# Reordering the handover from the query and key phase to attention, and the first two attention tiles, across the sync, tensor, scalar and vector queues

A Trainium2 kernel in raw Bass, reviewed for correctness before it was run.

## The reference

~~~python
import numpy as np
import jax
import jax.numpy as jnp
def _softmax(x, axis=-1):
    return jax.nn.softmax(x, axis=axis)
def _gelu(x):
    return jax.nn.gelu(x, approximate=True)
def _silu(x):
    return jax.nn.silu(x)
def _sigmoid(x):
    return jax.nn.sigmoid(x)
def _layernorm(x, axis=-1, eps=1e-05):
    m = jnp.mean(x, axis=axis, keepdims=True)
    v = jnp.var(x, axis=axis, keepdims=True)
    return (x - m) / jnp.sqrt(v + eps)
def _scatter_add(tgt, idx, src, axis=0):
    return tgt.at[idx].add(src)
def _segment_sum(src, seg, n):
    return jax.ops.segment_sum(src, seg, n)
kernel_name = 'mk_adj_preln_d2_adj_r2_f7a256'
def setup_inputs(seed: int=0):
    np.random.seed(seed)
    _w = jnp.asarray
    def _rec_inputs():
        import jax
        import jax.numpy as jnp
        _gk = jax.random.key(seed)
        x = 7.22e-05 + 1 * jax.random.normal(jax.random.fold_in(_gk, 1), (4096, 512), jnp.float32)
        _a = jax.random.bernoulli(jax.random.fold_in(_gk, 2), 0.00195312, (4096, 4096))
        _a = jnp.logical_or(_a, jnp.swapaxes(_a, -1, -2))
        _a = jnp.logical_or(_a, jnp.eye(4096, dtype=bool))
        _af = _a.astype(jnp.float32)
        adj = _af
        return (x, adj)
    x, adj = _rec_inputs()
    def _L0_gnn_setup():
        import jax, jax.numpy as jnp
        import numpy as np
        N = 4096
        D = 512
        key = jax.random.key(seed)
        ks = jax.random.split(key, 13)
        w_scale = 1.0 / np.sqrt(D)
        inp = {'query': jax.random.normal(ks[0], (N, D), dtype=jnp.float32), 'key': jax.random.normal(ks[1], (N, D), dtype=jnp.float32), 'value': jax.random.normal(ks[2], (N, D), dtype=jnp.float32), 'adj_matrix': jax.random.randint(ks[3], (N, N), 0, 2).astype(jnp.float32), 'Wq': jax.random.normal(ks[4], (D, D), dtype=jnp.float32) * w_scale, 'bq': jax.random.normal(ks[5], (D,), dtype=jnp.float32) * 0.01, 'Wk': jax.random.normal(ks[6], (D, D), dtype=jnp.float32) * w_scale, 'bk': jax.random.normal(ks[7], (D,), dtype=jnp.float32) * 0.01, 'Wv': jax.random.normal(ks[8], (D, D), dtype=jnp.float32) * w_scale, 'bv': jax.random.normal(ks[9], (D,), dtype=jnp.float32) * 0.01, 'Wm': jax.random.normal(ks[10], (D, D), dtype=jnp.float32) * w_scale, 'bm': jax.random.normal(ks[11], (D,), dtype=jnp.float32) * 0.01}
        return inp
    _L0_gnn_all = _L0_gnn_setup()
    _L0_gnn_in = {k: v for k, v in _L0_gnn_all.items() if k in ('key', 'value', 'Wq', 'bq', 'Wk', 'bk', 'Wv', 'bv', 'Wm', 'bm')}
    del _L0_gnn_all
    def _L1_gnn_setup():
        import jax, jax.numpy as jnp
        import numpy as np
        N = 4096
        IN_FEATURES = 512
        OUT_FEATURES = 512
        key = jax.random.key(seed)
        k_x, k_adj, k_w, k_b = jax.random.split(key, 4)
        x = jax.random.normal(k_x, (N, IN_FEATURES), dtype=jnp.float32)
        adj = jax.random.uniform(k_adj, (N, N), dtype=jnp.float32)
        stdv = 1.0 / np.sqrt(OUT_FEATURES)
        weight = jax.random.uniform(k_w, (IN_FEATURES, OUT_FEATURES), dtype=jnp.float32, minval=-stdv, maxval=stdv)
        bias = jax.random.uniform(k_b, (OUT_FEATURES,), dtype=jnp.float32, minval=-stdv, maxval=stdv)
        return {'x': x, 'adj': adj, 'weight': weight, 'bias': bias}
    _L1_gnn_all = _L1_gnn_setup()
    _L1_gnn_in = {k: v for k, v in _L1_gnn_all.items() if k in ('weight', 'bias')}
    del _L1_gnn_all
    return {'x': x, 'adj': adj, 'L0_gnn_key': _L0_gnn_in['key'], 'L0_gnn_value': _L0_gnn_in['value'], 'L0_gnn_Wq': _L0_gnn_in['Wq'], 'L0_gnn_bq': _L0_gnn_in['bq'], 'L0_gnn_Wk': _L0_gnn_in['Wk'], 'L0_gnn_bk': _L0_gnn_in['bk'], 'L0_gnn_Wv': _L0_gnn_in['Wv'], 'L0_gnn_bv': _L0_gnn_in['bv'], 'L0_gnn_Wm': _L0_gnn_in['Wm'], 'L0_gnn_bm': _L0_gnn_in['bm'], 'L1_gnn_weight': _L1_gnn_in['weight'], 'L1_gnn_bias': _L1_gnn_in['bias']}
def reference(x, adj, L0_gnn_key, L0_gnn_value, L0_gnn_Wq, L0_gnn_bq, L0_gnn_Wk, L0_gnn_bk, L0_gnn_Wv, L0_gnn_bv, L0_gnn_Wm, L0_gnn_bm, L1_gnn_weight, L1_gnn_bias):
    import jax
    import jax.numpy as jnp
    def _L0_gnn_ref(query, key, value, adj_matrix, Wq, bq, Wk, bk, Wv, bv, Wm, bm):
        import jax, jax.numpy as jnp
        import numpy as np
        N = 4096
        D = 512
        q = query @ Wq.T + bq
        k = key @ Wk.T + bk
        v = value @ Wv.T + bv
        scale = q.shape[0] ** 0.5
        scores = jnp.einsum('nd,md->nm', q, k) / scale
        adj_scores = scores * adj_matrix
        adj_scores = jnp.where(jnp.abs(adj_scores) < 1e-05, -1000000000.0, adj_scores)
        prob = jax.nn.softmax(adj_scores, axis=-1)
        x = jnp.einsum('nm,md->nd', prob, v)
        return x @ Wm.T + bm
    def _L1_gnn_ref(x, adj, weight, bias):
        import jax, jax.numpy as jnp
        import numpy as np
        N = 4096
        IN_FEATURES = 512
        OUT_FEATURES = 512
        support = jnp.matmul(x, weight)
        output = jnp.matmul(adj, support)
        return output + bias
    h = jnp.maximum(_layernorm(x, axis=-1), 0.0)
    x = x + _L0_gnn_ref(h, L0_gnn_key, L0_gnn_value, adj, L0_gnn_Wq, L0_gnn_bq, L0_gnn_Wk, L0_gnn_bk, L0_gnn_Wv, L0_gnn_bv, L0_gnn_Wm, L0_gnn_bm)
    h = jnp.maximum(_layernorm(x, axis=-1), 0.0)
    x = x + _L1_gnn_ref(h, adj, L1_gnn_weight, L1_gnn_bias)
    return x
_drawn_inputs = setup_inputs
def setup_inputs(seed=0):
    import zlib
    import numpy as np
    out = dict(_drawn_inputs(seed))
    spreads = {}
    factors = {'L0_gnn_bq': 64.0,
     'L0_gnn_bk': 64.0,
     'L0_gnn_bv': 5.008,
     'L0_gnn_bm': 4.352,
     'L1_gnn_bias': 8.0}
    for name, (base, spread) in spreads.items():
        noise = np.random.default_rng([zlib.crc32(name.encode()), seed]).standard_normal(out[name].shape)
        drawn = base * np.exp(spread * noise) if base else spread * noise
        out[name] = jnp.asarray(drawn.astype(out[name].dtype))
    for name, factor in factors.items():
        out[name] = (out[name] * factor).astype(out[name].dtype)
    return out
~~~

## The kernel before

This version passed the check below.

Parts that the change does not touch are left out, as marked.

~~~python
import concourse.bass as bass
from concourse import mybir
F32 = mybir.dt.float32
F16 = mybir.dt.float16
BF16 = mybir.dt.bfloat16
I32 = mybir.dt.int32
ALU = mybir.AluOpType
ACT = mybir.ActivationFunctionType
AX_X = mybir.AxisListType.X
AX_XY = mybir.AxisListType.XY
RMAX = bass.bass_isa.ReduceOp.max
RADD = bass.bass_isa.ReduceOp.add
P = 128
N = 4096
D = 512
DB = D // P
NT = N // P
GT = 4
NG = NT // GT
CH = N // D
HC = CH // 2
SC = N // HC
TG = NT // 4
KB = 1024
EPS = 1e-5
NEAR_ZERO = 1e-5
MASKED = -1e9
H_SCALE = 256.0
P_SHIFT = 9.0
TOP = 2.0 ** 14
SCORE_DIV = float(N) ** 0.5
EXPONENT_BITS = 0x7F800000
SUPPORT_SCALE = 1.0 / (H_SCALE * D)
# ... lines 34 to 46 left out
def program(nc, x, adj, key, value, wq, bq, wk, bk, wv, bv, wm, bm, w1, b1, out):
    from contextlib import ExitStack
    ctx = ExitStack()
    with ctx:
        def sb(name, shape, dt):
            return ctx.enter_context(nc.sbuf_tensor(name, shape, dt))
        def sem(name):
            return ctx.enter_context(nc.semaphore(name))
        q_scr = nc.dram_tensor("q_scr", (NT, P, 2 * DB * P), F16, kind="Internal").ap()
        w2_scr = nc.dram_tensor("w2_scr", (P, DB * 2 * D), F16, kind="Internal").ap()
        w1_scr = nc.dram_tensor("w1_scr", (P, DB * 2 * D), F16, kind="Internal").ap()
        o_scr = nc.dram_tensor("o_scr", (N, D), F32, kind="Internal").ap()
        x1_scr = nc.dram_tensor("x1_scr", (N, D), F32, kind="Internal").ap()
        KR = sb("key_region", [P, 16 * KB], F32)
        VR = sb("value_region", [P, 16 * KB], F32)
        R = sb("work_region", [P, 18 * KB], F32)
# ... lines 63 to 65 left out
        KT = view(KR, 0, 64, F16).rearrange("p (h a n) -> p h a n", h=2, a=DB)
        VV = view(VR, 0, 64, F16).rearrange("p (t h d) -> p t h d", h=2, d=D)
# ... lines 68 to 101 left out
        SUP = view(KR, 0, 64, F16).rearrange("p (t h d) -> p t h d", h=2, d=D)
# ... lines 103 to 139 left out
        PS = ctx.enter_context(nc.psum_tensor("ps", [P, 8, D], F32))
# ... lines 141 to 183 left out
        block = ctx.enter_context(nc.Block())
        def rows(t, n=1):
            return bass.ds(t * P, n * P)
        def group_rows(t, g):
# ... lines 188 to 194 left out
        VALUES_AFTER = {(0, n): n for n in range(1, NG - 1)}
# ... lines 196 to 232 left out
        def _(sp):
# ... lines 234 to 242 left out
            def group_loads(k, b):
                if not isinstance(k, int) or k >= 2:
                    sp.wait_ge(hT_made, GT * (k - 1))
                    sp.wait_ge(r_made, k - 1)
                if not isinstance(k, int) or k:
                    sp.dma_start(xg[b], group_rows(x, k)).then_inc(x_loaded[b], 16)
                if not isinstance(k, int) or k >= 2:
                    sp.wait_ge(key_scanned, k - 1)
                sp.dma_start(key32[:, bass.ds(k * GT, GT), :], group_rows(key, k)).then_inc(key_loaded[b], 16)
                wait_from(sp, value_scanned, k)
                sp.dma_start(value_scan, group_rows(value, k)).then_inc(vscan_in, 16)
            def store_queries(k):
                sp.wait_ge(q_hi, DB * (k + 1))
                sp.wait_ge(q_lo, DB * (k + 1))
                sp.dma_start(q_scr[bass.ds(k * GT, GT)].rearrange("s p m -> p s m"),
                             qst.rearrange("p s h a n -> p s (h a n)")).then_inc(q_stored, 16)
            group_loads(0, 0)
            group_loads(1, 1)
            sp.wait_ge(weight_product, 2 * DB + 2)
            sp.dma_start(w1_s, w1.rearrange("(a p) d -> p a d", p=P)).then_inc(w1_in, 16)
            group_loads(2, 0)
            with sp.Fori(1, NG // 2 - 1) as j:
                group_loads(2 * j + 1, 1)
                store_queries(2 * j - 2)
                group_loads(2 * j + 2, 0)
                store_queries(2 * j - 1)
            group_loads(NG - 1, 1)
            store_queries(NG - 4)
            store_queries(NG - 3)
            def load_values(g):
                sp.dma_start(value_homes[value_home(g)], group_rows(value, g)).then_inc(value_loaded[value_home(g)], 16)
            sp.wait_ge(value_scanned, NG)
            load_values(0)
            store_queries(NG - 2)
            for n, (home, staged, stored) in enumerate(((w2_scr, w2hl, w2_stored), (w1_scr, w1hl, w1_stored))):
                sp.wait_ge(weight_hi, n + 2)
                sp.wait_ge(weight_lo, n + 2)
                sp.dma_start(home, staged.rearrange("p a h d -> p (a h d)")).then_inc(stored, 16)
            sp.wait_ge(w2_stored, 16)
            load_values(1)
            sp.wait_ge(hT_made, NG * GT)
            sp.wait_ge(r_made, NG)
            sp.dma_start(tt[0], adj[rows(0), :]).then_inc(adj_in[0], 16)
            store_queries(NG - 1)
            sp.wait_ge(q_stored, 16 * NG)
            sp.wait_ge(w1_stored, 16)
            sp.dma_start(qT[0], q_scr[0].rearrange("p (h a n) -> p h a n", h=2, a=DB)).then_inc(q_in[0], 16)
            for g in range(2, NG):
                if g >= 4:
                    sp.wait_ge(value_hi, g - 2)
                    sp.wait_ge(value_lo, g - 2)
                load_values(g)
                if g == 3:
                    sp.wait_ge(q_product, NG * DB)
                    sp.dma_start(tt[1], adj[rows(1), :]).then_inc(adj_in[1], 16)
                    sp.dma_start(qT[1], q_scr[1].rearrange("p (h a n) -> p h a n", h=2, a=DB)).then_inc(q_in[1], 16)
            def store_context(t):
                sp.wait_ge(context_made, t + 1)
                sp.dma_start(o_scr[rows(t), :], o32).then_inc(context_stored, 16)
            def attention_loads(j, b):
                t = 2 * j + b
                sp.wait_ge(exp_made, HC * (t - 1))
                sp.dma_start(tt[b], adj[rows(t), :]).then_inc(adj_in[b], 16)
                sp.wait_ge(scores_full, CH * (t - 1))
                sp.dma_start(qT[b], q_scr[bass.ds(t, 1)].rearrange("o p (h a n) -> p (o h) a n", h=2, a=DB)).then_inc(q_in[b], 16)
            attention_loads(1, 0)
            with sp.Fori(1, NT // 2 - 1) as j:
# ... lines 310 to 316 left out
            def load_context(g):
                wait_from(sp, o_hi, g)
                wait_from(sp, o_lo, g)
                sp.dma_start(o_in, group_rows(o_scr, g)).then_inc(o_loaded, 16)
            sp.wait_ge(exp_made, HC * (NT - 1))
            sp.wait_ge(context_stored, 16 * (NT - 2))
            load_context(0)
            sp.dma_start(xs[0], group_rows(x, 0)).then_inc(x4_loaded[0], 16)
            sp.wait_ge(exp_made, HC * NT)
            sp.wait_ge(w2_stored, 16)
            sp.wait_ge(w1_stored, 16)
            sp.dma_start(w2p.rearrange("p a h d -> p (a h d)"), w2_scr).then_inc(proj_w_in, 16)
            sp.dma_start(w1p.rearrange("p a h d -> p (a h d)"), w1_scr).then_inc(proj_w_in, 16)
# ... lines 330 to 358 left out
            sp.wait_ge(h2_lo, NG - 1)
            sp.dma_start(tt[0], adj[rows(0), :]).then_inc(adj5_in[0], 16)
            store_x1(NG - 1)
            sp.wait_ge(support_full, NT)
            sp.dma_start(tt[1], adj[rows(1), :]).then_inc(adj5_in[1], 16)
            sp.wait_ge(x1b_stored, 16 * NG)
            for b in range(2):
                sp.dma_start(x1_in[b], x1_scr[rows(b), :]).then_inc(x1_loaded[b], 16)
            def store_out(t, b):
                sp.wait_ge(out_made, t + 1)
                sp.dma_start(out[rows(t), :], o_out[b]).then_inc(out_stored[b], 16)
            with sp.Fori(1, NT // 2) as j:
                for b in range(2):
                    t = 2 * j + b
                    sp.wait_ge(adj_rounded, t - 1)
                    sp.wait_ge(adj_compared, t - 1)
                    sp.dma_start(tt[b], adj[rows(t), :]).then_inc(adj5_in[b], 16)
                    store_out(t - 2, b)
                    sp.dma_start(x1_in[b], x1_scr[rows(t), :]).then_inc(x1_loaded[b], 16)
            for b in range(2):
                store_out(NT - 2 + b, b)
# ... lines 380 to 382 left out
            with sp.If(sp.value_load(flag[0:1, 0:1], min_val=0, max_val=1) > 0):
                def rest_traffic(t):
                    wait_from(sp, fix_stored, 16 * t)
                    sp.dma_start(tt[0], adj[rows(t), :]).then_inc(adj6_in, 16)
                    sp.dma_start(fix_in, out[rows(t), :]).then_inc(fix_loaded, 16)
                    sp.wait_ge(fix_made, t + 1)
                    sp.dma_start(out[rows(t), :], fix_out).then_inc(fix_stored, 16)
                rest_traffic(0)
                with sp.Fori(1, NT) as t:
# ... lines 392 to 394 left out
        def _(pool):
# ... lines 396 to 404 left out
            def query_step(a, g, d):
# ... lines 406 to 408 left out
                if d:
                    for o in range(DB):
                        pool.wait_ge(q_hi, DB * idx(d) + o + 1)
                        pool.tensor_tensor(qst[:, :, 1, o, :], q32[:, o % 2, :].rearrange("p (s n) -> p s n", s=GT),
                                           qst[:, :, 0, o, :], ALU.subtract).then_inc(q_lo, 1)
            pair = group_steps(query_step)
            with pool.Fori(1, NG // 2 - 1) as j:
# ... lines 416 to 418 left out
            def projection_step(a, g, d, e):
                if g:
# ... lines 421 to 424 left out
                    for s in range(GT):
                        pool.wait_ge(x1_made, GT * k + s + 1)
                        pool.tensor_tensor(x1b[:, s, :], xs[g[1]][:, s, :], b1_b, ALU.add).then_inc(x1b_made, 1)
                if a:
                    pool.wait_ge(x4_loaded[a[1]], 16 * a[0] + 16)
                    for s in range(GT):
                        pool.tensor_tensor(xs[a[1]][:, s, :], xs[a[1]][:, s, :], b2_b[:], ALU.add).then_inc(xb_made, 1)
            projection_steps(pool, projection_step)
            pool.wait_ge(misses_summed, 1)
            pool.partition_all_reduce(miss2[:, 1:2], miss2[:, 0:1], P, RADD).then_inc(misses_shared, 1)
        @block.tensor
        def _(pe):
# ... lines 437 to 478 left out
            def query_products(d):
                k = idx(d)
                pe.wait_ge(h_hi, GT * (k + 1))
                pe.wait_ge(h_lo, GT * (k + 1))
                if isinstance(k, int) and k == 0:
                    pe.wait_ge(weight_hi, 1)
                    pe.wait_ge(weight_lo, 1)
                for o in range(DB):
                    if not isinstance(k, int) or k:
                        pe.wait_ge(q32_made, DB * k + o - 3)
                    n = 0
                    for lh, rh in ((0, 0), (0, 1), (1, 0)):
# ... lines 491 to 495 left out
            def turn_x(g):
                k = idx(g)
                if not isinstance(k, int) or k:
                    pe.wait_ge(h_hi, GT * k)
                    pe.wait_ge(h_lo, GT * k)
                for s in range(GT):
                    pe.wait_ge(xn_made, GT * k + s + 1)
                    for a in range(DB):
                        last = pe.transpose(bank(s)[:, a * P:(a + 1) * P], xg[g[1]][:, s, a * P:(a + 1) * P], ident32[:])
                    last.then_inc(hT_made, 1)
            def query_step(a, g, d):
                if g:
                    turn_x(g)
                if d:
                    query_products(d)
            pair = group_steps(query_step)
            with pe.Fori(1, NG // 2 - 1) as j:
                pair(j)
            last_pair = NG // 2 - 1
            query_step((last_pair, 1), (last_pair, 0), (last_pair - 1, 1))
            query_step(None, (last_pair, 1), (last_pair, 0))
            def turn_keys(g):
                for t in range(GT * g, GT * g + GT):
                    if g >= 2:
                        pe.wait_ge(key_hi, t - 3)
                        pe.wait_ge(key_lo, t - 3)
                    for a in range(DB):
                        last = pe.transpose(key_bank(t)[:, a * P:(a + 1) * P], key32[:, t, a * P:(a + 1) * P], ident32[:])
                    last.then_inc(keyT_made, 1)
            pe.wait_ge(key_scanned, NG)
            pe.wait_ge(h_hi, NG * GT)
            pe.wait_ge(h_lo, NG * GT)
            turn_keys(0)
            query_products((last_pair, 1))
            pe.wait_ge(q32_made, NG * DB)
            turn_keys(1)
            def p_transposes(t, g):
                pe.wait_ge(p_hi, HC * t + g // 2 + 1)
                pe.wait_ge(p_lo, HC * t + g // 2 + 1)
                if g >= 2 or not isinstance(t, int) or t:
                    pe.wait_ge(pT_evacuated, TG * t + g)
                to = bank16(4 + g % 2)
                for m in range(4):
                    for h in range(2):
                        last = pe.transpose(to[:, 2 * m + h, :], phl[:, h, (4 * g + m) * P:(4 * g + m + 1) * P], ident16[:])
                last.then_inc(pT_made, 1)
            def context_products(t, g):
                pe.wait_ge(pT_evacuated, TG * t + g + 1)
                for m in range(4):
                    for i, (lh, rh) in enumerate(((0, 0), (0, 1), (1, 0))):
                        last = pe.matmul(bank(6), pT[:, g % 2, m, lh, :], VV[:, 4 * g + m, rh, :],
                                         start=(g == 0 and m == 0 and i == 0), stop=(g == TG - 1 and m == 3 and i == 2))
                return last
            def attention_step(s, c):
                if s:
                    t = idx(s)
                    pe.wait_ge(q_in[s[1]], 16 * s[0] + 16)
                    for n in range(CH):
                        if not c:
                            if n + 2 < NG:
                                turn_keys(n + 2)
                            pe.wait_ge(key_hi, GT * (n + 1))
                            pe.wait_ge(key_lo, GT * (n + 1))
                        if c and n == CH - 1:
                            p_transposes(idx(c), 0)
                        if n >= 4 or c:
                            pe.wait_ge(scores_scaled, CH * t + n - 3)
                        i = 0
                        for lh, rh in ((0, 0), (0, 1), (1, 0)):
                            for a in range(DB):
                                last = pe.matmul(bank(n % 4), qT[s[1]][:, lh, a, :], KT[:, rh, a, n * D:(n + 1) * D],
                                                 start=(i == 0), stop=(i == 3 * DB - 1))
                                i += 1
# ... lines 569 to 702 left out
        def _(act):
# ... lines 704 to 724 left out
            def upper_h(g):
                for s in range(GT):
                    act.wait_ge(hT_made, GT * idx(g) + s + 1)
                    act.activation(hT[g[1]][:, 0, :, s * P:(s + 1) * P], bank(s).rearrange("p (a n) -> p a n", a=DB),
                                   ACT.Relu).then_inc(h_hi, 1)
            def query(d, o):
                k = idx(d)
                act.wait_ge(q_product, DB * k + o + 1)
# ... lines 733 to 735 left out
                act.activation(q32[:, o % 2, :], bank(4 + o), ACT.Identity, bias=cq[:, o:o + 1],
                               scale=col(S_Q)).then_inc(q32_made, 1)
                act.wait_ge(q32_made, DB * k + o + 1)
                if o == 0:
                    wait_from(act, q_stored, 16 * k)
                act.copy(qst[:, :, 0, o, :], q32[:, o % 2, :].rearrange("p (s n) -> p s n", s=GT)).then_inc(q_hi, 1)
            def ahead_in_loop(a):
                return not isinstance(a[0], int) or a[0] > 0
            def query_step(a, g, d):
                if g:
                    upper_h(g)
                if d:
                    query(d, 0)
                if a and ahead_in_loop(a):
                    root(a)
                if d:
                    query(d, 1)
                if a and ahead_in_loop(a):
                    normalise(a)
                if d:
                    query(d, 2)
                    query(d, 3)
            pair = group_steps(query_step)
            with act.Fori(1, NG // 2 - 1) as j:
                pair(j)
            last_pair = NG // 2 - 1
            query_step((last_pair, 1), (last_pair, 0), (last_pair - 1, 1))
            query_step(None, (last_pair, 1), (last_pair, 0))
            act.wait_ge(scales_made, 2)
            for w, g, staged in ((w232, G_W2, w2hl), (w1_s, G_W1, w1hl)):
                act.activation(staged[:, :, 0, :], w, ACT.Copy, scale=col(g)).then_inc(weight_hi, 1)
            def upper_keys(g):
                for t in range(GT * g, GT * g + GT):
                    act.wait_ge(keyT_made, t + 1)
                    act.activation(KT[:, 0, :, t * P:(t + 1) * P], key_bank(t).rearrange("p (a n) -> p a n", a=DB),
                                   ACT.Copy, scale=col(G_K)).then_inc(key_hi, 1)
            def upper_values(g):
                home = value_home(g)
                act.wait_ge(value_loaded[home], 16 * ((g - 1) // 3 if g else 0) + 16)
                act.activation(VV[:, g * GT:(g + 1) * GT, 0, :], value_homes[home], ACT.Copy, scale=col(G_V)).then_inc(value_hi, 1)
            act.wait_ge(weight_hi, 3)
            act.wait_ge(weight_lo, 3)
            act.wait_ge(q_product, DB * (NG - 1))
            upper_keys(0)
            upper_values(0)
            for o in range(DB):
                query((last_pair, 1), o)
            upper_keys(1)
            def take_pT(t, g):
                act.wait_ge(pT_made, TG * t + g + 1)
                act.copy(pT[:, g % 2], bank16(4 + g % 2).rearrange("p (t h) n -> p t h n", h=2)).then_inc(pT_evacuated, 1)
            def attention_step(s, c):
                def magnitudes(n):
                    t = idx(s)
                    act.wait_ge(scores_scaled, CH * t + 2 * n + 2)
                    if n >= 2:
                        act.wait_ge(scores_masked, HC * t + n - 1)
                    elif c:
                        act.wait_ge(p_lo, HC * t)
                    else:
                        act.wait_ge(value_lo, 1)
                    act.activation(p32[:, n % 2, :], tt[s[1]][:, n * SC:(n + 1) * SC], ACT.Abs).then_inc(abs_made, 1)
                def exponentials(n):
                    t = idx(s)
                    if n == 0:
                        act.wait_ge(shift_made, t + 1)
                    if n >= 2:
                        act.wait_ge(p_lo, HC * t + n - 1)
                    act.activation(p32[:, n % 2, :], tt[s[1]][:, n * SC:(n + 1) * SC], ACT.Exp,
                                   bias=nbias[:, 2:3], scale=col(I_G), accum_out=rsum[:, n:n + 1]).then_inc(exp_made, 1)
                def upper_parts(n):
                    t = idx(s)
                    act.wait_ge(exp_made, HC * t + n + 1)
                    if not c:
                        act.wait_ge(value_lo, NG - 1)
                    if c:
                        act.wait_ge(pT_made, TG * idx(c) + 2 * n + 2)
                    act.copy(phl[:, 0, n * SC:(n + 1) * SC], p32[:, n % 2, :]).then_inc(p_hi, 1)
                if s and not c:
                    for n in range(CH):
                        if n + 2 < NG:
                            upper_keys(n + 2)
                        if (0, n) in VALUES_AFTER:
                            upper_values(VALUES_AFTER[0, n])
                        if n % 2 and n < CH - 1:
                            magnitudes(n // 2)
                elif s:
                    if isinstance(s[0], int) and idx(s) == 1:
                        upper_values(VALUES_AFTER[1, 0])
                    for n in range(HC - 1):
                        magnitudes(n)
                if c:
                    if isinstance(c[0], int) and idx(c) == 0:
                        act.wait_ge(value_lo, NG)
                    take_pT(idx(c), 0)
                if s:
                    magnitudes(HC - 1)
                if c:
                    take_pT(idx(c), 1)
                for g in range(2, TG):
                    if c:
                        take_pT(idx(c), g)
                    if s and g % 2 == 0:
                        exponentials(g // 2 - 1)
                    if s and g % 2:
                        upper_parts(g // 2 - 1)
                if s:
                    exponentials(HC - 1)
                    upper_parts(HC - 1)
            attention_steps(act, attention_step)
            def take_turned(to, g, s, bank0, made, evacuated):
                act.wait_ge(made, GT * g + s + 1)
                act.copy(to[:, s], bank16(bank0 + s % 2).rearrange("p (h a) n -> p h a n", h=2)).then_inc(evacuated, 1)
            def support_upper(e, s):
                t = GT * idx(e) + s
                act.wait_ge(support_full, t + 1)
                act.activation(SUP[:, bass.ds(t, 1), 0, :].rearrange("p t d -> p (t d)"), bank(6 + s % 2), ACT.Copy,
                               scale=SUPPORT_SCALE).then_inc(support_hi, 1)
            def projection_step(a, g, d, e):
# ... lines 855 to 880 left out
                take_h2(3)
            act.wait_ge(p_lo, HC * NT)
            projection_steps(act, projection_step)
            projection_step(None, None, None, (NG // 2 - 1, 1))
# ... lines 885 to 897 left out
        def _(dve):
# ... lines 899 to 917 left out
            def layernorm(a, base):
                X = xg[a[1]]
# ... lines 920 to 929 left out
                own.settle()
                dve.tensor_scalar(mv[:, :, 1], mv[:, :, 1], EPS, None, ALU.add).then_inc(var_made, 1)
            def norm_scales(a):
                dve.wait_ge(std_made, idx(a) + 1)
# ... lines 934 to 946 left out
            def row_terms(g):
                k = idx(g)
                dve.wait_ge(xn_made, GT * k + GT)
                for s in range(GT):
                    last = dve.scalar_tensor_tensor(junk[:, s, :], xg[g[1]][:, s, :], 0.0, u_b, ALU.max, ALU.mult,
                                                    accum_out=r_s[:, bass.ds(k * GT + s, 1)])
                last.then_inc(r_made, 1)
            def lower_h(g):
                for s in range(GT):
                    dve.wait_ge(h_hi, GT * idx(g) + s + 1)
                    dve.scalar_tensor_tensor(hT[g[1]][:, 1, :, s * P:(s + 1) * P], bank(s).rearrange("p (a n) -> p a n", a=DB), 0.0,
                                             hT[g[1]][:, 0, :, s * P:(s + 1) * P], ALU.max, ALU.subtract).then_inc(h_lo, 1)
            layernorm((0, 0), own.base + own.k)
            norm_scales((0, 0))
            scans((0, 0))
            dve.wait_ge(weight_evacuated, DB + 2)
            own.mark(dve.tensor_reduce(mx[:, 0:1], m32, AX_XY, ALU.max, apply_absolute_value=True))
            dve.tensor_reduce(mx[:, 1:2], cs[:, 0:DB], AX_X, ALU.max, apply_absolute_value=True).then_inc(maxima_made, 1)
            dve.wait_ge(maxima_shared, 1)
            own.mark(dve.tensor_scalar(sc[:, R0:R0 + 1], gmx[:, 0:1], float(D), gmx[:, 1:2], ALU.mult, ALU.add))
# ... lines 967 to 1010 left out
            for n, w in ((4, w232), (5, w1_s)):
                own.mark(dve.tensor_reduce(mx[:, n:n + 1], w, AX_XY, ALU.max, apply_absolute_value=True))
            dve.tensor_reduce(mx[:, 2:4], kmx[:], AX_X, ALU.max).then_inc(maxima_made, 1)
            lower_h((last_pair, 1))
            dve.wait_ge(maxima_shared, 2)
# ... lines 1016 to 1021 left out
            own.settle()
            own.mark(dve.reciprocal(col(I_G), col(G_ALL)))
            own.mark(dve.tensor_scalar(col(THR), col(G_ALL), NEAR_ZERO, None, ALU.mult))
            own.mark(dve.tensor_scalar(col(BIG), col(G_ALL), MASKED, None, ALU.mult))
            own.mark(dve.tensor_scalar(col(I_O), fl[:, 3:4], TOP ** -2, fl[:, 4:5], ALU.mult, ALU.mult))
            own.mark(dve.tensor_scalar(col(I_S), fl[:, 5:6], D / TOP, None, ALU.mult))
            own.settle()
            dve.wait_ge(r_made, NG)
            dve.tensor_scalar(r_s[:], r_s[:], col(S_R), col(R0), ALU.mult, ALU.add).then_inc(scales_made, 1)
            dve.wait_ge(scales_made, 2)
            for n, (w, g, staged) in enumerate(((w232, G_W2, w2hl), (w1_s, G_W1, w1hl))):
                dve.wait_ge(weight_hi, n + 2)
                dve.scalar_tensor_tensor(staged[:, :, 1, :], w, col(g), staged[:, :, 0, :], ALU.mult, ALU.subtract).then_inc(weight_lo, 1)
            def lower_keys(g):
                for t in range(GT * g, GT * g + GT):
                    dve.wait_ge(key_hi, t + 1)
                    dve.scalar_tensor_tensor(KT[:, 1, :, t * P:(t + 1) * P], key_bank(t).rearrange("p (a n) -> p a n", a=DB),
                                             col(G_K), KT[:, 0, :, t * P:(t + 1) * P], ALU.mult, ALU.subtract).then_inc(key_lo, 1)
            def lower_values(g):
                dve.wait_ge(value_hi, g + 1)
                dve.scalar_tensor_tensor(VV[:, g * GT:(g + 1) * GT, 1, :], value_homes[value_home(g)], col(G_V),
                                         VV[:, g * GT:(g + 1) * GT, 0, :], ALU.mult, ALU.subtract).then_inc(value_lo, 1)
            lower_keys(0)
            lower_values(0)
            lower_keys(1)
            att = Chain(dve, dve_att)
            def mask_chunk(t, T, m):
                wide = T[:, m * SC:(m + 1) * SC]
                dve.wait_ge(abs_made, HC * t + m + 1)
                dve.tensor_scalar(p32[:, m % 2, :], p32[:, m % 2, :], col(THR), col(BIG),
                                  ALU.is_lt, ALU.mult).then_inc(hidden_found, 1)
                dve.wait_ge(hidden_found, HC * t + m + 1)
                dve.tensor_tensor(wide, wide, p32[:, m % 2, :], ALU.add).then_inc(scores_masked, 1)
                dve.wait_ge(scores_masked, HC * t + m + 1)
                dve.tensor_reduce(rmax[:, m:m + 1], wide, AX_X, ALU.max).then_inc(max_chunk, 1)
            def attention_step(s, c):
                if s:
                    t = idx(s)
                    T = tt[s[1]]
                    dve.wait_ge(adj_in[s[1]], 16 * s[0] + 16)
                    for n in range(CH):
                        if not c and n + 2 < NG:
                            lower_keys(n + 2)
                        dve.wait_ge(scores_full, CH * t + n + 1)
                        chunk = T[:, n * D:(n + 1) * D]
                        dve.scalar_tensor_tensor(chunk, bank(n % 4), r_s[:, bass.ds(t, 1)], chunk,
                                                 ALU.add, ALU.mult).then_inc(scores_scaled, 1)
                        if isinstance(t, int) and (t, n) in VALUES_AFTER:
                            lower_values(VALUES_AFTER[t, n])
                        if n % 2 == 0 and n:
                            mask_chunk(t, T, n // 2 - 1)
                    mask_chunk(t, T, HC - 1)
                    dve.wait_ge(max_chunk, HC * t + HC)
                    att.rebase(2 * t)
                    att.mark(dve.tensor_reduce(nbias[:, 0:1], rmax[:], AX_X, ALU.max))
                    att.settle()
                    att.mark(dve.tensor_scalar(nbias[:, 1:2], nbias[:, 0:1], col(I_G), -1.0, ALU.mult, ALU.mult))
                    att.settle()
                    dve.tensor_scalar(nbias[:, 2:3], nbias[:, 1:2], P_SHIFT, None, ALU.add).then_inc(shift_made, 1)
                if s:
                    for m in range(HC):
                        dve.wait_ge(p_hi, HC * t + m + 1)
                        dve.tensor_tensor(phl[:, 1, m * SC:(m + 1) * SC], p32[:, m % 2, :],
                                          phl[:, 0, m * SC:(m + 1) * SC], ALU.subtract).then_inc(p_lo, 1)
                if c:
                    dve.wait_ge(context_full, idx(c) + 1)
                    wait_from(dve, context_stored, 16 * idx(c))
                    dve.tensor_scalar(o32, bank(6), linv[:, 1:2], None, ALU.mult).then_inc(context_made, 1)
                if s:
                    dve.wait_ge(exp_made, HC * t + HC)
                    dve.tensor_reduce(linv[:, 0:1], rsum[:], AX_X, ALU.add).then_inc(sum_made, 1)
                    dve.wait_ge(sum_made, t + 1)
                    dve.reciprocal(linv[:, 1:2], linv[:, 0:1]).then_inc(inverse_made, 1)
                    dve.wait_ge(inverse_made, t + 1)
            attention_steps(dve, attention_step)
            dve.wait_ge(proj_w_in, 48)
            proj = Chain(dve, dve_proj)
            PER4 = 5
            def support_lower(e, s):
                t = GT * idx(e) + s
                dve.wait_ge(support_hi, t + 1)
                home = SUP[:, bass.ds(t, 1)]
                dve.scalar_tensor_tensor(home[:, :, 1, :].rearrange("p t d -> p (t d)"), bank(6 + s % 2), SUPPORT_SCALE,
                                         home[:, :, 0, :].rearrange("p t d -> p (t d)"), ALU.mult, ALU.subtract).then_inc(support_lo, 1)
            def projection_step(a, g, d, e):
                def first_x1(s):
                    k, X = idx(g), xs[g[1]]
                    if s == 0:
                        dve.wait_ge(xb_made, GT * k + GT)
                    dve.wait_ge(proj_full, GT * k + s + 1)
                    dve.scalar_tensor_tensor(X[:, s, :], bank(4 + s % 2), col(I_O), X[:, s, :],
                                             ALU.mult, ALU.add).then_inc(x1_made, 1)
                def statistics(s):
                    dve.wait_ge(x1_made, GT * idx(g) + s + 1)
                    return dve.bn_stats(stats[:, s, :], xs[g[1]][:, s, :])
                if a:
                    dve.wait_ge(o_hi, idx(a) + 1)
                    dve.tensor_tensor(ohl[:, 1], o_in, ohl[:, 0], ALU.subtract).then_inc(o_lo, 1)
                if g:
                    first_x1(0)
                    first_x1(1)
                    statistics(0)
                if d:
                    dve.wait_ge(h2_hi, idx(d) + 1)
                    dve.scalar_tensor_tensor(h2hl[:, 1].rearrange("p s d -> p (s d)"), xs[d[1]].rearrange("p s d -> p (s d)"), 0.0,
                                             h2hl[:, 0].rearrange("p s d -> p (s d)"), ALU.max, ALU.subtract).then_inc(h2_lo, 1)
                if g:
                    k, X = idx(g), xs[g[1]]
# ... lines 1130 to 1140 left out
                    proj.settle()
                    dve.tensor_scalar(mv[:, :, 1], mv[:, :, 1], EPS, None, ALU.add).then_inc(var4_made, 1)
                    dve.wait_ge(std4_made, k + 1)
                    proj.mark(dve.reciprocal(rs[:], rs[:]))
# ... lines 1145 to 1148 left out
                    for s in range(GT):
                        dve.tensor_scalar(X[:, s, :], X[:, s, :], mv[:, s, 0:1], rs[:, s:s + 1],
                                          ALU.subtract, ALU.mult).then_inc(xn4_made, 1)
                    assert proj.k == PER4
                if e:
# ... lines 1154 to 1156 left out
            def conv_round(j, b):
# ... lines 1158 to 1161 left out
                wait_from(dve, adj_compared, t)
                dve.tensor_copy(a_bf[:, b, :], tt[b]).then_inc(adj_rounded, 1)
            def conv_compare(j, b):
                t = 2 * j + b
# ... lines 1166 to 1171 left out
            def conv_out(j, b):
# ... lines 1173 to 1175 left out
                wait_from(dve, out_stored[b], 16 * j)
                dve.scalar_tensor_tensor(o_out[b], bank(6 + b), col(I_S), x1_in[b], ALU.mult, ALU.add).then_inc(out_made, 1)
            def conv_pair(j):
                conv_step(j, 1)
# ... lines 1180 to 1193 left out
            dve.wait_ge(adj_compared, NT)
            dve.tensor_reduce(miss2[:, 0:1], miss[:], AX_X, ALU.add).then_inc(misses_summed, 1)
            dve.wait_ge(misses_shared, 1)
            dve.tensor_scalar(flag[:], miss2[:, 1:2], 1.0, None, ALU.min).then_inc(flag_made, 1)
            dve.wait_ge(flag_made, 1)
            with dve.If(dve.value_load(flag[0:1, 0:1], min_val=0, max_val=1) > 0):
                dve.tensor_tensor(sup32, SUP[:, :, 0, :], SUP[:, :, 1, :], ALU.add).then_inc(sup32_made, 1)
                def rest_step(t):
                    dve.wait_ge(adj6_in, 16 * t + 16)
                    dve.tensor_copy(a_bf[:, 0, :], tt[0]).then_inc(rounded6, 1)
                    dve.wait_ge(rounded6, t + 1)
                    dve.tensor_tensor(tt[1], tt[0], a_bf[:, 0, :], ALU.subtract).then_inc(rest_made, 1)
                    dve.wait_ge(rest_full, t + 1)
                    dve.wait_ge(fix_loaded, 16 * t + 16)
                    wait_from(dve, fix_stored, 16 * t)
                    dve.scalar_tensor_tensor(fix_out, bank(6), col(I_S), fix_in, ALU.mult, ALU.add).then_inc(fix_made, 1)
                rest_step(0)
                with dve.Fori(1, NT) as t:
                    rest_step(t)
_INS = ["x", "adj", "L0_gnn_key", "L0_gnn_value", "L0_gnn_Wq", "L0_gnn_bq", "L0_gnn_Wk", "L0_gnn_bk",
        "L0_gnn_Wv", "L0_gnn_bv", "L0_gnn_Wm", "L0_gnn_bm", "L1_gnn_weight", "L1_gnn_bias"]
def kernel(**inputs):
# ... lines 1216 to 1221 left out
    for name in _INS:
        a = _np.ascontiguousarray(inputs[name])
        arrays[f"in_{name}_dram"] = a
        args.append(nc.dram_tensor(f"in_{name}_dram", a.shape, _mybir.dt.from_np(a.dtype), kind="ExternalInput").ap())
    args.append(nc.dram_tensor("out_dram", (N, D), F32, kind="ExternalOutput").ap())
# ... lines 1227 to 1230 left out
~~~

## The change

The change shortens the start of attention. The first adjacency tile and the first query tile load earlier, the last query group is evacuated around the first key group, and the second key group is transposed bank by bank as the query banks come free. The low halves of tile 0's probabilities move into tile 1's score loop on the vector engine, and their sum right behind that loop, so that engine no longer idles on tile 0's exponentials. The last value group's upper split moves into tile 0's step so that the vector engine finds it ready.

~~~diff
--- before.py
+++ after.py
@@ -272,22 +272,23 @@
             def load_values(g):
                 sp.dma_start(value_homes[value_home(g)], group_rows(value, g)).then_inc(value_loaded[value_home(g)], 16)
             sp.wait_ge(value_scanned, NG)
             load_values(0)
+            sp.wait_ge(hT_made, NG * GT)
+            sp.wait_ge(r_made, NG)
+            sp.dma_start(tt[0], adj[rows(0), :]).then_inc(adj_in[0], 16)
             store_queries(NG - 2)
             for n, (home, staged, stored) in enumerate(((w2_scr, w2hl, w2_stored), (w1_scr, w1hl, w1_stored))):
                 sp.wait_ge(weight_hi, n + 2)
                 sp.wait_ge(weight_lo, n + 2)
                 sp.dma_start(home, staged.rearrange("p a h d -> p (a h d)")).then_inc(stored, 16)
+            sp.wait_ge(w1_stored, 16)
+            sp.wait_ge(q_stored, 16 * (NG - 1))
+            sp.dma_start(qT[0], q_scr[0].rearrange("p (h a n) -> p h a n", h=2, a=DB)).then_inc(q_in[0], 16)
             sp.wait_ge(w2_stored, 16)
             load_values(1)
-            sp.wait_ge(hT_made, NG * GT)
-            sp.wait_ge(r_made, NG)
-            sp.dma_start(tt[0], adj[rows(0), :]).then_inc(adj_in[0], 16)
             store_queries(NG - 1)
             sp.wait_ge(q_stored, 16 * NG)
-            sp.wait_ge(w1_stored, 16)
-            sp.dma_start(qT[0], q_scr[0].rearrange("p (h a n) -> p h a n", h=2, a=DB)).then_inc(q_in[0], 16)
             for g in range(2, NG):
                 if g >= 4:
                     sp.wait_ge(value_hi, g - 2)
                     sp.wait_ge(value_lo, g - 2)
@@ -515,8 +516,10 @@
             query_step((last_pair, 1), (last_pair, 0), (last_pair - 1, 1))
             query_step(None, (last_pair, 1), (last_pair, 0))
             def turn_keys(g):
                 for t in range(GT * g, GT * g + GT):
+                    if g == 1:
+                        pe.wait_ge(q32_made, (NG - 1) * DB + t - GT + 1)
                     if g >= 2:
                         pe.wait_ge(key_hi, t - 3)
                         pe.wait_ge(key_lo, t - 3)
                     for a in range(DB):
@@ -526,9 +529,8 @@
             pe.wait_ge(h_hi, NG * GT)
             pe.wait_ge(h_lo, NG * GT)
             turn_keys(0)
             query_products((last_pair, 1))
-            pe.wait_ge(q32_made, NG * DB)
             turn_keys(1)
             def p_transposes(t, g):
                 pe.wait_ge(p_hi, HC * t + g // 2 + 1)
                 pe.wait_ge(p_lo, HC * t + g // 2 + 1)
@@ -772,15 +774,17 @@
             def upper_values(g):
                 home = value_home(g)
                 act.wait_ge(value_loaded[home], 16 * ((g - 1) // 3 if g else 0) + 16)
                 act.activation(VV[:, g * GT:(g + 1) * GT, 0, :], value_homes[home], ACT.Copy, scale=col(G_V)).then_inc(value_hi, 1)
+            query((last_pair, 1), 0)
+            query((last_pair, 1), 1)
             act.wait_ge(weight_hi, 3)
             act.wait_ge(weight_lo, 3)
             act.wait_ge(q_product, DB * (NG - 1))
             upper_keys(0)
+            query((last_pair, 1), 2)
+            query((last_pair, 1), 3)
             upper_values(0)
-            for o in range(DB):
-                query((last_pair, 1), o)
             upper_keys(1)
             def take_pT(t, g):
                 act.wait_ge(pT_made, TG * t + g + 1)
                 act.copy(pT[:, g % 2], bank16(4 + g % 2).rearrange("p (t h) n -> p t h n", h=2)).then_inc(pT_evacuated, 1)
@@ -819,18 +823,18 @@
                             upper_values(VALUES_AFTER[0, n])
                         if n % 2 and n < CH - 1:
                             magnitudes(n // 2)
                 elif s:
-                    if isinstance(s[0], int) and idx(s) == 1:
-                        upper_values(VALUES_AFTER[1, 0])
                     for n in range(HC - 1):
                         magnitudes(n)
                 if c:
                     if isinstance(c[0], int) and idx(c) == 0:
                         act.wait_ge(value_lo, NG)
                     take_pT(idx(c), 0)
                 if s:
                     magnitudes(HC - 1)
+                if s and not c:
+                    upper_values(VALUES_AFTER[1, 0])
                 if c:
                     take_pT(idx(c), 1)
                 for g in range(2, TG):
                     if c:
@@ -1053,12 +1057,24 @@
                 dve.wait_ge(hidden_found, HC * t + m + 1)
                 dve.tensor_tensor(wide, wide, p32[:, m % 2, :], ALU.add).then_inc(scores_masked, 1)
                 dve.wait_ge(scores_masked, HC * t + m + 1)
                 dve.tensor_reduce(rmax[:, m:m + 1], wide, AX_X, ALU.max).then_inc(max_chunk, 1)
+            def lower_probs(t, m):
+                dve.wait_ge(p_hi, HC * t + m + 1)
+                dve.tensor_tensor(phl[:, 1, m * SC:(m + 1) * SC], p32[:, m % 2, :],
+                                  phl[:, 0, m * SC:(m + 1) * SC], ALU.subtract).then_inc(p_lo, 1)
+            FIRST_SPLIT_AFTER = {2: 0, 3: 1, 5: 2, 6: 3}
+            def inverse_of_sum(t):
+                dve.wait_ge(exp_made, HC * t + HC)
+                dve.tensor_reduce(linv[:, 0:1], rsum[:], AX_X, ALU.add).then_inc(sum_made, 1)
+                dve.wait_ge(sum_made, t + 1)
+                dve.reciprocal(linv[:, 1:2], linv[:, 0:1]).then_inc(inverse_made, 1)
+                dve.wait_ge(inverse_made, t + 1)
             def attention_step(s, c):
                 if s:
                     t = idx(s)
                     T = tt[s[1]]
+                    second = isinstance(t, int) and t == 1
                     dve.wait_ge(adj_in[s[1]], 16 * s[0] + 16)
                     for n in range(CH):
                         if not c and n + 2 < NG:
                             lower_keys(n + 2)
@@ -1067,33 +1083,32 @@
                         dve.scalar_tensor_tensor(chunk, bank(n % 4), r_s[:, bass.ds(t, 1)], chunk,
                                                  ALU.add, ALU.mult).then_inc(scores_scaled, 1)
                         if isinstance(t, int) and (t, n) in VALUES_AFTER:
                             lower_values(VALUES_AFTER[t, n])
-                        if n % 2 == 0 and n:
+                        if second and n in FIRST_SPLIT_AFTER:
+                            lower_probs(0, FIRST_SPLIT_AFTER[n])
+                        if n % 2 == 0 and n and not second:
                             mask_chunk(t, T, n // 2 - 1)
-                    mask_chunk(t, T, HC - 1)
+                    if second:
+                        inverse_of_sum(0)
+                    for m in range(0 if second else HC - 1, HC):
+                        mask_chunk(t, T, m)
                     dve.wait_ge(max_chunk, HC * t + HC)
                     att.rebase(2 * t)
                     att.mark(dve.tensor_reduce(nbias[:, 0:1], rmax[:], AX_X, ALU.max))
                     att.settle()
                     att.mark(dve.tensor_scalar(nbias[:, 1:2], nbias[:, 0:1], col(I_G), -1.0, ALU.mult, ALU.mult))
                     att.settle()
                     dve.tensor_scalar(nbias[:, 2:3], nbias[:, 1:2], P_SHIFT, None, ALU.add).then_inc(shift_made, 1)
-                if s:
+                if s and c:
                     for m in range(HC):
-                        dve.wait_ge(p_hi, HC * t + m + 1)
-                        dve.tensor_tensor(phl[:, 1, m * SC:(m + 1) * SC], p32[:, m % 2, :],
-                                          phl[:, 0, m * SC:(m + 1) * SC], ALU.subtract).then_inc(p_lo, 1)
+                        lower_probs(idx(s), m)
                 if c:
                     dve.wait_ge(context_full, idx(c) + 1)
                     wait_from(dve, context_stored, 16 * idx(c))
                     dve.tensor_scalar(o32, bank(6), linv[:, 1:2], None, ALU.mult).then_inc(context_made, 1)
-                if s:
-                    dve.wait_ge(exp_made, HC * t + HC)
-                    dve.tensor_reduce(linv[:, 0:1], rsum[:], AX_X, ALU.add).then_inc(sum_made, 1)
-                    dve.wait_ge(sum_made, t + 1)
-                    dve.reciprocal(linv[:, 1:2], linv[:, 0:1]).then_inc(inverse_made, 1)
-                    dve.wait_ge(inverse_made, t + 1)
+                if s and c:
+                    inverse_of_sum(idx(s))
             attention_steps(dve, attention_step)
             dve.wait_ge(proj_w_in, 48)
             proj = Chain(dve, dve_proj)
             PER4 = 5
~~~

## The check

The check is the build for the chip, then a run in the instruction-level simulator with its race detector on. The run must end, and the outputs must be finite and agree with the reference within bounds. The ways it can end:

A. it passes
B. a data race: two accesses to the same memory (SBUF, PSUM or DRAM) that nothing orders, a PSUM bank conflict among them
C. a semaphore race: a wait that different increments can meet, or an increment or clear that is not ordered with a wait and can change what the wait sees
D. deadlock or hang: instructions wait on each other for ever, whether the build finds the cycle, the simulator stops, or the run times out
E. NaN or inf turns up in an output or on the way
F. wrong values: finite, but they differ from the reference by more than the check allows
G. a read of memory that was never written or still holds another tile's data, or an access out of bounds
H. the build refuses the kernel: no space, an operand or instruction that the hardware rules do not allow, or a check of the builder such as low-precision accumulation
I. the chip stops the program with an error

## The review, before the run

Constants: NG=8, DB=4, GT=4, CH=8, HC=4, NT=32.

**Early `qT[0]` load (least trusted).** The load now waits for `w1_stored` 16 and `q_stored` 16*7. Only stores 0 to 6 have been issued by then, so 112 means all seven have landed. `q_scr[0]` is complete, and store 7 later writes rows 28–31 only.

The open point is what shares SBUF with `qT[0]`, because the view definitions are not shown. The old code waited for `q_stored` 128, which also covered `qst`, `q32` and the last products.
- During attention, R's 72 KiB holds `tt` (32), `phl` (16), `p32` (8), the block of value home 1 (8) and 8 more.
- `qT` must avoid every value home, so it belongs in that last 8 KiB.
- The new code keeps `w1_stored` in front of the load and `q_stored` 128 in front of homes 2 and 3. That fits `qT` over `w1hl` and `qst` under a home.
- If `qst` were under `qT[0]`, the load would race with `query((last_pair, 1), ...)`.

**Early `tt[0]` load.** It keeps `hT_made` 32 and `r_made` 8, the same pair that frees `xg` in `group_loads`. Two 8 KiB `xg` buffers match one 16 KiB `tt`.

**Query group 7 on ACT.** `query(…,0)` waits for `q_product` 29 and `q_stored` 112.
- PE reaches those products after `turn_keys(0)`, which needs nothing from ACT's later code.
- SP reaches store 6 after `r_made` 8 and `hT_made` 32, both earlier work. No cycle.
- `upper_keys(0)` still follows the weight waits. `upper_keys(1)` still follows all four queries.

**Key banks.** Group 1 now waits per tile: t=4 needs `q32_made` 29, up to t=7 needing 32. These free banks 4 to 7 in order. The g>=2 waits on `key_hi`, `key_lo` ≥ t−3 are consistent with `key_bank(t)` being 4+t%4 from t=4. PE and ACT then work on different banks, so no collision.

**Last value group.** `upper_values(7)` waits for `value_loaded[1]` 48. SP's load 7 needs `value_hi` and `value_lo` 5, met at (0,4). `upper_keys(7)` has already seen `keyT_made` 32, so key group 7 has been read. DVE's `lower_values(7)` at (1,0) needs `value_hi` 8, which ACT now gives before its first exponential of tile 0.

**Crossed waits between ACT step 0 and DVE step 1.**
- `exponentials(2)` needs `p_lo` 1. DVE gives it after n=2, having needed only `p_hi` 1.
- `exponentials(3)` needs `p_lo` 2, given after n=3 on `p_hi` 2.
- `lower_probs(0,2)` after n=5 needs `p_hi` 3, and m=3 after n=6 needs `p_hi` 4. Both follow.
- Had the last value split stayed in ACT's step 1, this would close a cycle; it was moved.
- PE at n=7 runs `p_transposes(0,0)` on `p_lo` 1, already given. Its score products wait for `scores_scaled` 12.
- ACT's `magnitudes(0)` of tile 1 waits for `p_lo` 4 (DVE n=6). `magnitudes(2)` waits for `scores_masked` 5, from `mask_chunk(1,0)` after the loop, which needs only `abs_made` 5. `magnitudes(3)` needs `pT_made` 1 and `value_lo` 8, both done.

**Buffer reuse.**
- `p32`: exp(2) and exp(3) overwrite after the matching `p_lo`; tile 1's Abs after `p_lo` 4.
- `phl`: ACT waits for `value_lo` 7, and DVE's low half follows `p_hi`.
- `nbias` and `rsum`: `inverse_of_sum(0)` waits for `exp_made` 4 before `nbias` is rewritten. Tile 1's exp waits for `shift_made` 2, after the sum was read.
- `linv`: inverse 0 precedes context 0, and inverse 1 follows it.
- The masked add after the scaling write on DVE is ordered through `abs_made`.
- PE reads VV group 7 after `pT_evacuated`, behind ACT's `value_lo` 8.

**Counts.** `p_lo` still totals 4 per tile, 128 in all, and `inverse_made` totals 32. `second` is true only for the static t=1; loop trips keep the old order. The last step has no `s`, as before.

**Numerics and shapes.** The operations and operands are the same; only order changes.

Chances: A 82%, B 10%, C 1%, D 4%, E 0.5%, F 1%, G 1%, H 0.5%, I 0%.

Forecast: A

## The result

The version passed the check.

## An earlier try

An earlier version of this change deadlocked:

~~~text
DeadlockException: Deadlock detected!
simulate(): machine quiescent with 54 timeline(s) still parked — deadlock:
  core 0 I-1713: parked on DeviceAcquire { device: Engine { engine: PE, component: WAIT_STAGE }, role: OTHER, parts: DeviceParts { mask: 65535, mode: 0 } }
  core 0 I-1713: parked on SemWait { wait: SyncWait { sync_type: semaphore, id: 151, ant_name: Some("scores_scaled"), wait_mode: sem_ge_imm, wait_value: Some(10), wait_reg: None }, receive_overhead_ns: 29 }
  core 0 I-1714: parked on DeviceAcquire { device: Engine { engine: PE, component: WAIT_STAGE }, role: OTHER, parts: DeviceParts { mask: 65535, mode: 0 } }
  core 0 I-1715: parked on DeviceAcquire { device: Engine { engine: PE, component: WAIT_STAGE }, role: OTHER, parts: DeviceParts { mask: 65535, mode: 0 } }
  core 0 I-1716: parked on DeviceAcquire { device: Engine { engine: PE, component: WAIT_STAGE }, role: OTHER, parts: DeviceParts { mask: 65535, mode: 0 } }
  core 0 I-1717: parked on DeviceAcquire { device: Engine { engine: PE, component: WAIT_STAGE }, role: OTHER, parts: DeviceParts { mask: 65535, mode: 0 } }
[cut]
~~~

From that version to this one:

~~~diff
--- before.py
+++ after.py
@@ -818,28 +818,28 @@
                 if s and not c:
                     for n in range(CH):
                         if n + 2 < NG:
                             upper_keys(n + 2)
                         if (0, n) in VALUES_AFTER:
                             upper_values(VALUES_AFTER[0, n])
                         if n % 2 and n < CH - 1:
                             magnitudes(n // 2)
                 elif s:
-                    if isinstance(s[0], int) and idx(s) == 1:
-                        upper_values(VALUES_AFTER[1, 0])
                     for n in range(HC - 1):
                         magnitudes(n)
                 if c:
                     if isinstance(c[0], int) and idx(c) == 0:
                         act.wait_ge(value_lo, NG)
                     take_pT(idx(c), 0)
                 if s:
                     magnitudes(HC - 1)
+                if s and not c:
+                    upper_values(VALUES_AFTER[1, 0])
                 if c:
                     take_pT(idx(c), 1)
                 for g in range(2, TG):
                     if c:
                         take_pT(idx(c), g)
                     if s and g % 2 == 0:
                         exponentials(g // 2 - 1)
                     if s and g % 2:
                         upper_parts(g // 2 - 1)
~~~

## Which parts matter

Each of these was run through the same check:

- the change without its part at lines 276 to 289 (from `store_queries(NG - 2)`) of the kernel before: passed the check
- the change without its part at lines 1071 to 1095 (from `if n % 2 == 0 and n:`) of the kernel before: passed the check

## Why

**Last value group against the first probability splits.** This is the place where an earlier try decides. In that try the DVE code was the same, but ACT ran `upper_values(VALUES_AFTER[1, 0])` at the start of its step for tile 1.

The tool shows PE parked on `scores_scaled` at 10. PE's wait is `CH * t + n - 3`, so 10 can only be tile 1, n=5. PE had already passed n=4, which needs 9. The count was therefore exactly 9: DVE had scaled chunk 0 of tile 1 and no more.

The next DVE line after that scaling is `lower_values(VALUES_AFTER[t, n])`, which waits for `value_hi`. In that version's ACT order, the matching increment came after all of tile 0's step. Within that step `exponentials(2)` waits for `p_lo` at 1. DVE's first `p_lo` comes from `lower_probs(0, 0)` after n=2 of tile 1, behind the parked `lower_values`. ACT held `value_hi` behind `p_lo`, and DVE held `p_lo` behind `value_hi`. The ACT and DVE entries of that message are cut, so their side is read from the code.

The passing version places the split after tile 0's `magnitudes(HC - 1)`, before any `exponentials` of tile 0. Nothing it needs comes from tile 1: its load follows `value_hi` and `value_lo` at 5, which `VALUES_AFTER` places at (0, 4).

With the DVE part (lines 1071 to 1095) left out, the check also passed. DVE then splits tile 0 inside tile 0's step, and the early `upper_values` does no harm. So the DVE move needs the ACT move, and not the reverse.

**The other crossed waits.** `exponentials(3)` needs `p_lo` 2, given after n=3, which itself needs only `p_hi` 2. The splits after n=5 and n=6 need `p_hi` 3 and 4, and both then follow. Running split 1 before split 0 would raise `p_lo` to 1 while split 0 had not yet read `p32[:, 0]`, which `exponentials(2)` then overwrites (not run); swapping in a split that needs `p_hi` 3 before `p_lo` 1 would park both engines (not run).

**Tile 0's sum.** `inverse_of_sum(0)` stands before `shift_made` 2. Tile 1's first exponential waits for `shift_made` at t+1 = 2, so it cannot overwrite `rsum` before the reduction. Moving the call below that increment would leave `rsum` unordered (not run). `linv` for tile 1 is still written after `context_made` for tile 0, in DVE order.

**Key group 1.** `(NG - 1) * DB + t - GT + 1` gives 29, 30, 31, 32 for t = 4 to 7. Query output o of group 7 sits in `bank(4 + o)`, and `q32_made` 29 means o=0 has been read. If key tile t uses bank t for these four, each bank is released by its own wait; the definition of `key_bank` is left out. Without the `+ 1`, t=4 would wait for 28 and could write bank 4 under ACT's read (not run). There is no cycle: ACT's `upper_keys(0)`, now between the queries, waits for `keyT_made` from `turn_keys(0)`, which PE runs before `query_products`.

**Early loads.** `tt[0]` keeps `hT_made` 32 and `r_made` 8. `qT[0]` waits for `q_stored` 112. Store 7 is issued later, so at that point only stores 0 to 6 can count, and 112 means all seven landed. Loads 2 and up keep `q_stored` 128 in front. With this part (lines 276 to 289) left out the check passed as well, so no other part depends on it.

**Not settled by code.** The views of `qT`, `qst` and the weight stages are left out. That `qT[0]` does not lie over `qst` is shown by the clean race detector, not by a printed line. No run left out the PE wait or the reordered queries alone.

## On a chip

The pass does not show whether the earlier loads and splits save time on a chip. The order of the query store before its reload should carry over: it rests on the code's `q_stored` wait at the full count, and the Trainium skill's page "DMA: Bandwidth & Descriptors" says that only the full count means the data has landed.

## The review in hindsight

The review forecast A and was right. The step that decided it was "Had the last value split stayed in ACT's step 1, this would close a cycle; it was moved." The earlier try is that very arrangement, and its wait for `scores_scaled` 10 puts DVE's count at 9, right before `lower_values` in tile 1.

The counts that go with it also stand: `p_lo` 1 after n=2, `p_lo` 2 after n=3, and `p_hi` 3 and 4 for the later splits.

The place it trusted least, the early `qT[0]` load, turned out clean. Its argument there was an inference from which waits had been kept, and it said so; the view lines that would prove it are left out.

## What to carry to other kernels

When work moves on one engine from one tile's step into the next, list every wait that now stands in front of it, and check that no increment those waits need comes later on an engine that is itself waiting for the moved work. Here the splits had moved on DVE in both versions: with the earlier value split on ACT the check passed, without it the run deadlocked. When reading a deadlock message, turn the parked semaphore value back into tile and chunk; where the wait just passed needs exactly one less, the two together give the exact count, and so the short stretch of the other engine's code, between that increment and the next, in which to look for its wait.
